# A change to a kernel

A Trainium2 kernel in Tile for eight cores. Each change is traced through the code before it is run; then its result is given, and at the end why.

## The inputs

From the reference program:

~~~python
kernel_name = 'mk_decoder_postln_d1_seqx_r8_79df36'
~~~

The reference program's inputs, by name, type and shape, before any split over the cores:

~~~text
x: bfloat16 [1, 1024, 128]
ctx_1024: bfloat16 [1, 6404, 128]
L0_attn_Wu: bfloat16 [128, 128]
L0_attn_bu: bfloat16 [128]
L0_attn_Wv: bfloat16 [128, 128]
L0_attn_bv: bfloat16 [128]
L0_attn_W1: bfloat16 [64, 64]
L0_attn_b1: bfloat16 [64]
L0_attn_W2: bfloat16 [64, 64]
L0_attn_b2: bfloat16 [64]
L0_attn_W3: bfloat16 [64, 128]
L0_attn_b3: bfloat16 [128]
L0_attn_Wo: bfloat16 [128, 128]
L0_attn_bo: bfloat16 [128]
L0_xattn_ln_l_w: bfloat16 [128]
L0_xattn_ln_l_b: bfloat16 [128]
L0_xattn_ln_c_w: bfloat16 [128]
L0_xattn_ln_c_b: bfloat16 [128]
L0_xattn_Wq: bfloat16 [128, 1024]
L0_xattn_Wkv: bfloat16 [128, 2048]
L0_xattn_Wo: bfloat16 [1024, 128]
L0_xattn_bo: bfloat16 [128]
L0_ffn_Wr: bfloat16 [8, 128]
L0_ffn_We: bfloat16 [8, 128, 128]
~~~

## The kernel

This version passes the check below.

~~~python
import math
import ml_dtypes
import numpy as np
import concourse.bass as bass
import concourse.tile as tile
from concourse import mybir
from concourse.kernels.custom_comms.mesh import tile_mesh_einops_device
BF = mybir.dt.bfloat16
F32 = mybir.dt.float32
ACT = mybir.ActivationFunctionType
ALU = mybir.AluOpType
AX = mybir.AxisListType
ENG = mybir.EngineType
C8 = ("core_a", "core_b", "hbm")
GROUPS = [list(range(8))]
EPS = 1e-5
CAP = 385
E11 = float(np.exp(11.0))
EM11 = float(np.exp(-11.0))
def input_shard_spec():
    return {
        "L0_attn_Wu": (None, C8),
        "L0_attn_bu": (C8,),
        "L0_attn_Wv": (None, C8),
        "L0_attn_bv": (C8,),
        "L0_attn_W3": (None, C8),
        "L0_attn_b3": (C8,),
        "L0_xattn_Wq": (None, C8),
        "L0_xattn_Wo": (C8, None),
    }
def _tables():
    bf = ml_dtypes.bfloat16
    L, E = 1024, 64
    pos = np.arange(L, dtype=np.float64)[:, None]
    div = np.exp(np.arange(0, E, 2, dtype=np.float64) * -(math.log(10000.0) / E))
    pe = np.zeros((L, E))
    pe[:, 0::2] = np.sin(pos * div)
    pe[:, 1::2] = np.cos(pos * div)
    peT = pe.T.astype(np.float32)
    hi = peT.astype(bf)
    lo = (peT - hi.astype(np.float32)).astype(bf)
    pe_hl = np.concatenate([hi, lo], 0)
    th = np.pi * (2 * np.arange(128) + 1) / 256.0
    r = np.arange(128)
    t = np.arange(256)
    fwd = np.concatenate([np.cos(np.outer(r, th)), -np.sin(np.outer(r, th))], 1)
    inv = np.concatenate([np.cos(np.outer(th, t)), -np.sin(np.outer(th, t))], 1) / 128.0
    eye = np.eye(128)
    cen = eye - 1.0 / 128
    up = np.triu(np.ones((128, 128)), 1)
    sel = np.tile(np.eye(16), (8, 1))
    sel2 = np.zeros((128, 12))
    sel2[:24] = np.tile(np.eye(12), (2, 1))
    dec = np.exp(-0.01 * (np.arange(8)[None, :] * 128 + np.arange(128)[:, None])).astype(np.float32)
    dhi = dec.astype(bf)
    dlo = (dec - dhi.astype(np.float32)).astype(bf)
    ca = np.concatenate([eye, fwd, dhi, dlo], 1).astype(np.float32).astype(bf)
    cb = np.concatenate([inv, cen, up, sel, sel2], 1).astype(np.float32).astype(bf)
    return pe_hl, ca, cb
def kernel(tc, ins, outs):
    nc = tc.nc
    out = outs[0]
    pe_np, ca_np, cb_np = _tables()
    pe_d = nc.inline_tensor(pe_np, name="tab_pe")
    ca_d = nc.inline_tensor(ca_np, name="tab_ca")
    cb_d = nc.inline_tensor(cb_np, name="tab_cb")
    pid = nc.partition_id()
    with (
        tc.sbuf_pool(name="const", bufs=1) as cp,
        tc.sbuf_pool(name="work", bufs=1) as wp,
        tc.sbuf_pool(name="ptile", bufs=7) as pp,
        tc.sbuf_pool(name="ep", bufs=2) as ep,
        tc.psum_pool(name="psS", bufs=2) as psS,
        tc.psum_pool(name="psO", bufs=1) as psO,
        tc.psum_pool(name="psM", bufs=2) as psM,
        tc.manual_schedule(engines={ENG.PE, ENG.Activation, ENG.DVE}),
    ):
        def bank():
            return psM.tile([128, 512], F32, name="m", tag="m")
        def bankb():
            return psM.tile([128, 1024], BF, name="mb", tag="m")
        def obank():
            return psO.tile([128, 512], F32, name="oda"), psO.tile([128, 512], F32, name="odb")
        def sbank():
            return psS.tile([128, 2, 512], F32, name="S", tag="S")
        mm = nc.tensor.matmul
        V, A = nc.vector, nc.scalar
        pe = cp.tile([128, 1024], BF, name="pe")
        ca = cp.tile([128, 400], BF, name="ca")
        cb = cp.tile([128, 796], BF, name="cb")
        x_nat = cp.tile([128, 8, 128], BF, name="x_nat")
        cx = cp.tile([128, 6, 128], BF, name="cx")
        cxe = cp.tile([128, 2, 128], BF, name="cxe")
        cxt = cp.tile([4, 128], BF, name="cxt")
        w1 = cp.tile([128, 64], BF, name="w1")
        w2 = cp.tile([128, 64], BF, name="w2")
        w3 = cp.tile([128, 16], BF, name="w3")
        b12 = cp.tile([128, 2], BF, name="b12")
        wuv = cp.tile([128, 32], BF, name="wuv")
        row = cp.tile([1, 48], BF, name="row")
        colsb = cp.tile([128, 6], BF, name="colsb")
        dec = cp.tile([128, 8], F32, name="dec")
        wo1 = cp.tile([128, 128], BF, name="wo1")
        wq = cp.tile([128, 128], BF, name="wq")
        wkv = cp.tile([128, 2, 1024], BF, name="wkv")
        wkvo = cp.tile([128, 2, 128], BF, name="wkvo")
        wo2 = cp.tile([128, 128], BF, name="wo2")
        wr_n = cp.tile([8, 128], BF, name="wr_n")
        we = cp.tile([128, 8, 128], BF, name="we")
        ctx = ins["ctx_1024"][0]
        def rowload(eng, a, n, name):
            eng.dma_start(row[0:1, a : a + n], ins[name][:].unsqueeze(0))
        def colload(eng, dst, name):
            eng.dma_start(dst, ins[name][:].unsqueeze(1))
        def dup(eng, dst, name, n):
            src = ins[name][:, :] if n > 1 else ins[name][:].unsqueeze(1)
            eng.dma_start(dst, src.unsqueeze(0).to_broadcast([2, 64, n]))
        nc.sync.dma_start(pe[:], pe_d[:, :])
        dup(nc.scalar, w1[:], "L0_attn_W1", 64)
        dup(nc.scalar, b12[:, 0:1], "L0_attn_b1", 1)
        nc.sync.dma_start(x_nat[:], ins["x"][0].rearrange("(p a) d -> p a d", a=8))
        nc.sync.dma_start(ca[:], ca_d[:, :])
        dup(nc.sync, w2[:], "L0_attn_W2", 64)
        dup(nc.sync, b12[:, 1:2], "L0_attn_b2", 1)
        nc.sync.dma_start(wuv[:, 0:16], ins["L0_attn_Wu"][:, :])
        nc.sync.dma_start(wuv[:, 16:32], ins["L0_attn_Wv"][:, :])
        nc.sync.dma_start(cx[:], ctx[bass.ds(pid * 768, 768), :].rearrange("(p j) d -> p j d", j=6))
        wkv_v = ins["L0_xattn_Wkv"][:, :].rearrange("d (g n) -> d g n", g=2)
        dup(nc.gpsimd, w3[:], "L0_attn_W3", 16)
        rowload(nc.gpsimd, 0, 16, "L0_attn_bu")
        rowload(nc.gpsimd, 16, 16, "L0_attn_bv")
        rowload(nc.gpsimd, 32, 16, "L0_attn_b3")
        colload(nc.sync, colsb[:, 3:4], "L0_xattn_ln_c_w")
        colload(nc.sync, colsb[:, 4:5], "L0_xattn_ln_c_b")
        nc.sync.dma_start(wkv[:], wkv_v)
        nc.sync.dma_start(cb[:], cb_d[:, :])
        nc.sync.dma_start(wo1[:], ins["L0_attn_Wo"][:, :])
        nc.sync.dma_start(wq[:], ins["L0_xattn_Wq"][:, :])
        colload(nc.sync, colsb[:, 0:1], "L0_attn_bo")
        colload(nc.sync, colsb[:, 1:2], "L0_xattn_ln_l_w")
        colload(nc.sync, colsb[:, 2:3], "L0_xattn_ln_l_b")
        colload(nc.sync, colsb[:, 5:6], "L0_xattn_bo")
        nc.sync.dma_start(cxe[:], ctx[6144:6400, :].rearrange("(p j) d -> p j d", j=2))
        nc.sync.dma_start(cxt[:], ctx[6400:6404, :])
        nc.sync.dma_start(wkvo[:], wkv_v[:, :, bass.ds(pid * 128, 128)])
        nc.sync.dma_start(wo2[:], ins["L0_xattn_Wo"][:, :])
        nc.sync.dma_start(wr_n[:], ins["L0_ffn_Wr"][:, :])
        ident = ca[:, 0:128]
        fwd = ca[:, 128:384]
        inv = cb[:, 0:512]
        cen = cb[:, 512:640]
        upm = cb[:, 640:768]
        sel = cb[:, 768:784]
        sel2 = cb[0:24, 784:796]
        A.preload_act_table_set("gelu_apprx_tanh_and_others")
        ones = cp.tile([128, 128], BF, name="ones")
        V.memset(ones[:], 1.0)
        w3z = cp.tile([128, 2, 16], BF, name="w3z")
        V.memset(w3z[:], 0.0)
        avg = cp.tile([128, 128], BF, name="avg")
        V.memset(avg[:], 1.0 / 128)
        epsb = cp.tile([128, 2], F32, name="epsb")
        V.memset(epsb[:, 0:1], EPS)
        V.memset(epsb[:, 1:2], EPS * EPS)
        mhalf = cp.tile([128, 16], F32, name="mhalf")
        V.memset(mhalf[:], -0.5)
        econ = cp.tile([128, 2], F32, name="econ")
        V.memset(econ[:], float(np.e))
        kTz = cp.tile([128, 4, 2, 128], BF, name="kTz")
        V.memset(kTz[:], 0.0)
        def prsqrt(o, i, R, n):
            nc.gpsimd.tensor_scalar(o, i, EPS, None, op0=ALU.add)
            nc.gpsimd.tensor_tensor(o, o, mhalf[0:R, 0:n], op=ALU.pow)
        def stats(srcs, mv_):
            R = mv_.shape[0]
            sts = [ep.tile([128, 6], F32, name=f"bst{j}") for j in range(len(srcs))]
            for st, src in zip(sts, srcs):
                V.bn_stats(st[0:R, :], src)
            for j, st in enumerate(sts):
                V.bn_aggr(mv_[:, j, :], st[0:R, :])
        mvs = [wp.tile([128, 2, 2], F32, name=f"mv{h}") for h in range(3)]
        crs = [wp.tile([128, 2], F32, name=f"crs{h}") for h in range(3)]
        cns = [wp.tile([128, 2, 128], BF, name=f"cn{h}") for h in range(3)]
        cTs = [cp.tile([128, 256], BF, name=f"cT{h}") for h in range(3)]
        def cstat(h):
            stats([cx[:, 2 * h + j, :] for j in range(2)], mvs[h])
            prsqrt(crs[h][:], mvs[h][:, :, 1], 128, 2)
        def cnorm(h, eng):
            for j in range(2):
                eng.tensor_scalar(cns[h][:, j, :], cx[:, 2 * h + j, :], mvs[h][:, j, 0:1], crs[h][:, j : j + 1], op0=ALU.subtract, op1=ALU.mult)
        def ctransp(h):
            ps = bankb()
            for j in range(2):
                nc.tensor.transpose(ps[:, j * 128 : j * 128 + 128], cns[h][:, j, :], ident)
            A.activation(cTs[h][:], ps[:, 0:256], ACT.Identity, bias=cols[:, 4:5], scale=cols[:, 3:4])
        kvS = [cp.tile([128, 8, 512], BF, name=f"kvS{h}") for h in range(3)]
        kvR = [cp.tile([128, 8, 512], BF, name=f"kvR{h}") for h in range(3)]
        def kv_unit(h, u, bk, eng):
            if u < 4:
                for g in range(2):
                    c0 = (2 * u + g) * 128
                    mm(bk[:, 256 * g : 256 * g + 256], wkv[:, 0, c0 : c0 + 128], cTs[h][:], start=True, stop=True, skip_group_check=True)
                dst = kvS[h][:, 2 * u : 2 * u + 2, 0:256]
                src = bk.rearrange("p (s c) -> p s c", s=2)
            else:
                j, q = divmod(u - 4, 2)
                mm(bk, cTs[h][:, 128 * j : 128 * j + 128], wkv[:, 1, q * 512 : q * 512 + 512], start=True, stop=True, skip_group_check=True)
                dst = kvS[h][:, 4 * q : 4 * q + 4, 256 + 128 * j : 384 + 128 * j]
                src = bk.rearrange("p (s c) -> p s c", s=4)
            eng(dst, src)
        def kv_send(h):
            tile_mesh_einops_device(tc, kvR[h][:], kvS[h][:], rearrange="R p S f -> S p R f", replica_groups=GROUPS, stream=f"c{h}")
        b12f = cp.tile([128, 2], F32, name="b12f")
        V.tensor_copy(b12f[:, 0:1], b12[:, 0:1])
        sc1 = sbank()
        for hf in range(2):
            hs = slice(64 * hf, 64 * hf + 64)
            mm(sc1[hs, 0, :], w1[:], pe[:, hf * 512 : hf * 512 + 512], start=True, stop=True, skip_group_check=True)
        h1 = wp.tile([128, 512], BF, name="h1")
        A.activation(h1[:], sc1[:, 0, :], ACT.Gelu_apprx_tanh, bias=b12f[:, 0:1])
        xT = cp.tile([128, 1024], BF, name="xT")
        xTv = xT[:].rearrange("d (p a) -> d a p", a=8)
        px = [bankb(), bankb()]
        pxv = [t[:, 0:512].rearrange("d (a p) -> d a p", a=4) for t in px]
        for i in range(4):
            nc.tensor.transpose(pxv[0][:, i, :], x_nat[:, i, :], ident)
        V.tensor_copy(xTv[:, 0:4, :], pxv[0])
        V.tensor_copy(b12f[:, 1:2], b12[:, 1:2])
        for hf in range(2):
            hs = slice(64 * hf, 64 * hf + 64)
            mm(sc1[hs, 1, :], w2[hs, :], h1[hs, :], start=True, stop=True, skip_group_check=True)
        for i in range(4, 8):
            nc.tensor.transpose(pxv[1][:, i - 4, :], x_nat[:, i, :], ident)
        V.tensor_copy(xTv[:, 4:8, :], pxv[1])
        V.tensor_tensor(dec[:], ca[:, 384:392], ca[:, 392:400], op=ALU.add)
        for hf in range(2):
            V.tensor_copy(w3z[64 * hf : 64 * hf + 64, hf, :], w3[64 * hf : 64 * hf + 64, :])
        h2 = wp.tile([128, 512], BF, name="h2")
        A.activation(h2[:], sc1[:, 1, :], ACT.Gelu_apprx_tanh, bias=b12f[:, 1:2])
        A.preload_act_table_set("natural_log_exp_and_others")
        oda, odb = obank()
        pu = oda[:, 0:256].rearrange("p (a c) -> p a c", a=8)
        mm(pu, ones[0:1, :], row[0:1, 0:32].unsqueeze(1).to_broadcast([1, 8, 32]), start=True, stop=False, skip_group_check=True)
        for tb in range(8):
            mm(pu[:, tb, :], xT[:, tb * 128 : tb * 128 + 128], wuv[:], start=False, stop=True, skip_group_check=True)
        vb = wp.tile([128, 8, 16], BF, name="vb")
        V.tensor_copy(vb[:], pu[:, :, 16:32])
        sc2 = sbank()
        ph = sc2[:, 0, 0:128].rearrange("p (a c) -> p a c", a=8)
        mm(ph, ones[0:1, :], row[0:1, 32:48].unsqueeze(1).to_broadcast([1, 8, 16]), start=True, stop=False, skip_group_check=True)
        for tb in range(8):
            mm(ph[:, tb, :], h2[:, (tb % 4) * 128 : (tb % 4) * 128 + 128], w3z[:, tb // 4, :], start=False, stop=True, skip_group_check=True)
        hd = wp.tile([128, 8, 16], BF, name="hd")
        V.tensor_tensor(hd[:], ph, dec[:].unsqueeze(2).to_broadcast([128, 8, 16]), op=ALU.mult)
        def spectrum(bk, src):
            pv = bk.rearrange("p (b a c) -> p b a c", b=2, a=8)
            for ri in range(2):
                mm(pv[:, ri], fwd[:, ri * 128 : ri * 128 + 128], src, start=True, stop=True, skip_group_check=True)
            return pv
        pv = spectrum(odb[:, 0:256], vb[:])
        sc3 = sbank()
        pvh = spectrum(sc3[:, 0, 0:256], hd[:])
        vri = wp.tile([128, 2, 8, 16], BF, name="vri")
        vsw = wp.tile([128, 2, 8, 16], BF, name="vsw")
        hri = wp.tile([128, 2, 8, 16], BF, name="hri")
        V.tensor_copy(vri[:], pv)
        A.copy(hri[:], pvh)
        A.activation(vsw[:, 0], pv[:, 1], ACT.Copy, scale=-1.0)
        A.copy(vsw[:, 1], pv[:, 0])
        ub = wp.tile([128, 8, 16], F32, name="ub")
        A.copy(ub[:], pu[:, :, 0:16])
        cols = cp.tile([128, 6], F32, name="cols")
        A.copy(cols[:, 3:5], colsb[:, 3:5])
        cstat(0)
        py = bank()
        pyv = py[:, 0:256].rearrange("p (b a c) -> p b a c", b=2, a=8)
        AC, VC = A.copy, V.tensor_copy
        kva, kvb_ = sbank(), sbank()
        kbs = [oda[:], odb[:], kva[:, 0, :], kvb_[:, 0, :]]
        for k in range(8):
            for w, src in ((0, vri), (1, vsw)):
                n = 8 - k
                t = wp.tile([128, 2, 8, 16], BF, name=f"t{w}{k}")
                hb = hri[:, w, k, :].unsqueeze(1).unsqueeze(1).to_broadcast([128, 2, n, 16])
                V.tensor_tensor(t[:, :, 0:n, :], src[:, :, 0:n, :], hb, op=ALU.mult)
                mm(pyv[:, :, k:8, :], ident, t[:, :, 0:n, :], start=(k == 0 and w == 0), stop=(k == 7 and w == 1), skip_group_check=True)
            if k == 2:
                cnorm(0, V)
                ctransp(0)
            if k >= 6:
                kv_unit(0, k - 6, kbs[k - 6], AC)
        ys = wp.tile([128, 2, 8, 16], BF, name="ys")
        V.tensor_copy(ys[:], pyv)
        kv_unit(0, 2, kbs[2], AC)
        cstat(1)
        ps = bank()
        pc = ps[:, 0:128].rearrange("p (a c) -> p a c", a=8)
        for ri in range(2):
            mm(pc, inv[:, ri * 256 : ri * 256 + 128], ys[:, ri], start=(ri == 0), stop=False, skip_group_check=True)
        for ri in range(2):
            mm(pc[:, 1:8, :], inv[:, ri * 256 + 128 : ri * 256 + 256], ys[:, ri, 0:7, :], start=False, stop=(ri == 1), skip_group_check=True)
        yb = wp.tile([128, 8, 16], BF, name="yb")
        V.tensor_tensor(yb[:], pc, ub[:], op=ALU.mult)
        kv_unit(0, 3, kbs[3], AC)
        cstat(2)
        ysend = wp.tile([16, 1024], BF, name="ysend")
        pt = bankb()
        for tb in range(8):
            nc.tensor.transpose(pt[0:16, tb * 128 : tb * 128 + 128], yb[:, tb, :], ident)
        V.tensor_copy(ysend[:, 0:512], pt[0:16, 0:512])
        kv_unit(0, 4, kbs[0], AC)
        A.copy(ysend[:, 512:1024], pt[0:16, 512:1024])
        yT = cp.tile([128, 1024], BF, name="yT")
        tile_mesh_einops_device(tc, yT[:], ysend[:], repeat="R c n -> S (R c) n", replica_groups=GROUPS, stream="y")
        for u in range(5, 8):
            kv_unit(0, u, kbs[u % 4], AC)
        kv_send(0)
        cnorm(1, V)
        ctransp(1)
        V.tensor_copy(cols[:, 0:3], colsb[:, 0:3])
        wm = wp.tile([128, 1], F32, name="wm")
        V.tensor_reduce(wm[:], wo1[:], axis=AX.X, op=ALU.add)
        wqf = cp.tile([128, 128], BF, name="wqf")
        V.tensor_scalar(wqf[:], wq[:], cols[:, 1:2], 0.125, op0=ALU.mult, op1=ALU.mult)
        wmn = wp.tile([128, 128], BF, name="wmn")
        V.tensor_scalar(wmn[:], avg[:], wm[:], -1.0, op0=ALU.mult, op1=ALU.mult)
        ps = bank()
        mm(ps[:, 0:1], wq[:], colsb[:, 2:3], start=True, stop=True, skip_group_check=True)
        mm(ps[:, 1:2], cen, colsb[:, 0:1], start=True, stop=True, skip_group_check=True)
        mm(ps[:, 2:3], cen, colsb[:, 5:6], start=True, stop=True, skip_group_check=True)
        bcol = cp.tile([128, 3], F32, name="bcol")
        V.tensor_copy(bcol[:], ps[:, 0:3])
        V.tensor_scalar(bcol[:, 0:1], bcol[:, 0:1], 0.125, None, op0=ALU.mult)
        b_q, b_o1, b_o2 = [bcol[:, i : i + 1] for i in range(3)]
        kv_unit(1, 0, kbs[0], AC)
        kv_unit(1, 1, kbs[1], VC)
        cnorm(2, V)
        ctransp(2)
        for u in range(2, 5):
            kv_unit(1, u, kbs[u % 4], VC if u % 2 else AC)
        x1 = cp.tile([128, 1024], F32, name="x1")
        qT = cp.tile([128, 1024], BF, name="qT")
        def zmm(dst, sl):
            mm(dst, cen, xT[:, sl], start=True, stop=False)
            mm(dst, wo1[:], yT[:, sl], start=False, stop=False)
            mm(dst, wmn[:], yT[:, sl], start=False, stop=True)
        s0 = slice(0, 256)
        pzb, pvb = bank(), bank()
        pz, pvar = pzb[:, 0:256], pvb[:, 0:256]
        zmm(pz, s0)
        sq = ep.tile([128, 256], BF, name="sq1")
        A.activation(sq[:], pz, ACT.Square, bias=b_o1)
        mm(pvar, avg[:], sq[:], start=True, stop=True)
        kv_unit(1, 5, kbs[1], VC)
        l2 = ep.tile([128, 256], F32, name="l2")
        A.activation(l2[:], pvar, ACT.Ln, bias=epsb[:, 1:2], scale=1.0 + EPS)
        A.activation(l2[:], l2[:], ACT.Exp, scale=-0.5)
        lat = ep.tile([128, 256], BF, name="lat")
        V.scalar_tensor_tensor(lat[:], pz, b_o1, l2[:], op0=ALU.add, op1=ALU.mult)
        zt = sbank()
        mm(zt[:, 0, 0:256], wqf[:], lat[:], start=True, stop=True)
        l1 = ep.tile([128, 256], F32, name="l1")
        A.activation(l1[:], pvar, ACT.Ln, bias=epsb[:, 0:1])
        A.activation(l1[:], l1[:], ACT.Exp, scale=-0.5)
        V.tensor_scalar(qT[:, s0], zt[:, 0, 0:256], b_q, None, op0=ALU.add)
        kv_unit(1, 6, oda[:], AC)
        kv_unit(1, 7, odb[:], VC)
        kv_send(1)
        wrT = cp.tile([128, 8], BF, name="wrT")
        vT = cp.tile([128, 128], BF, name="vT")
        Pt = cp.tile([128, 2, 256], BF, name="Pt")
        kE = cp.tile([128, 256], BF, name="kE")
        vE = cp.tile([128, 2, 128], BF, name="vE")
        def bg_kv():
            V.scalar_tensor_tensor(x1[:, s0], pz, b_o1, l1[:], op0=ALU.add, op1=ALU.mult)
            yield 0, 396
            for u in range(8):
                kv_unit(2, u, bank()[:], VC)
                yield (1 if u % 2 else 0), 600
            kv_send(2)
        def bg_first():
            mve = wp.tile([128, 2, 2], F32, name="mve")
            mvt = wp.tile([4, 1, 2], F32, name="mvt")
            stats([cxe[:, j, :] for j in range(2)], mve)
            stats([cxt[:]], mvt)
            rse = wp.tile([128, 2], F32, name="rse")
            prsqrt(rse[:], mve[:, :, 1], 128, 2)
            rst = wp.tile([4, 1], F32, name="rst")
            prsqrt(rst[:], mvt[:, :, 1], 4, 1)
            yield 1, 850
            zs = wp.tile([128, 768], F32, name="zs")
            sqr = wp.tile([128, 768], BF, name="sqr")
            V.memset(we[:, 0, 0:2], 0.0)
            nc.sync.dma_start(we[:], ins["L0_ffn_We"][:, :, :].rearrange("e d f -> d e f"))
            for c in range(3):
                cs = slice(256 * c, 256 * c + 256)
                ps = bank()
                zmm(ps[:, 0:256], slice(256 + 256 * c, 512 + 256 * c))
                V.tensor_scalar(zs[:, cs], ps[:, 0:256], b_o1, None, op0=ALU.add)
                V.tensor_tensor(sqr[:, cs], zs[:, cs], zs[:, cs], op=ALU.mult)
                yield 1, 730
            ps = bank()
            for b in range(6):
                mm(ps[:, b : b + 1], sqr[:, 128 * b : 128 * b + 128], avg[:, 0:1], start=True, stop=True, skip_group_check=True)
            rr = wp.tile([128, 12], F32, name="rr")
            V.tensor_scalar(rr[:, 0:6], ps[:, 0:6], 1.0 + EPS, EPS * EPS, op0=ALU.mult, op1=ALU.add)
            V.tensor_scalar(rr[:, 6:12], ps[:, 0:6], EPS, None, op0=ALU.add)
            nc.gpsimd.tensor_tensor(rr[:], rr[:], mhalf[:, 0:12], op=ALU.pow)
            cne = wp.tile([128, 2, 128], BF, name="cne")
            for j in range(2):
                V.tensor_scalar(cne[:, j, :], cxe[:, j, :], mve[:, j, 0:1], rse[:, j : j + 1], op0=ALU.subtract, op1=ALU.mult)
            cnt = wp.tile([4, 128], BF, name="cnt")
            V.tensor_scalar(cnt[:], cxt[:], mvt[:, 0, 0:1], rst[:], op0=ALU.subtract, op1=ALU.mult)
            yield 1, 850
            psb = bankb()
            for j in range(2):
                nc.tensor.transpose(psb[:, 128 * j : 128 * j + 128], cne[:, j, :], ident)
            nc.tensor.transpose(psb[:, 256:260], cnt[:], ca[0:4, 0:4])
            nc.tensor.transpose(psb[:, 264:272], wr_n[:], ca[0:8, 0:8])
            cTe = wp.tile([128, 260], BF, name="cTe")
            V.tensor_scalar(cTe[:], psb[:, 0:260], cols[:, 3:4], cols[:, 4:5], op0=ALU.mult, op1=ALU.add)
            V.tensor_copy(wrT[:], psb[:, 264:272])
            yield 1, 450
            ps = bank()
            mm(ps[:, 0:260], wkvo[:, 0, :], cTe[:], start=True, stop=True, skip_group_check=True)
            V.tensor_copy(kE[:], ps[:, 0:256])
            for p in range(4):
                for h in range(2):
                    hs = slice(64 * h, 64 * h + 64)
                    V.tensor_copy(kTz[hs, p, h, 32 * p : 32 * p + 4], ps[hs, 256:260])
            yield 1, 850
            ps = bank()
            for j in range(2):
                mm(ps[:, 128 * j : 128 * j + 128], cTe[:, 128 * j : 128 * j + 128], wkvo[:, 1, :], start=True, stop=True, skip_group_check=True)
            for p in range(4):
                mm(ps[32 * p : 32 * p + 4, 256:384], cTe[:, 256:260], wkvo[:, 1, :], start=True, stop=True, skip_group_check=True)
            V.tensor_copy(vE[:], ps[:, 0:256].rearrange("p (j c) -> p j c", j=2))
            for p in range(4):
                V.tensor_copy(vT[32 * p : 32 * p + 4, :], ps[32 * p : 32 * p + 4, 256:384])
            yield 1, 1000
            rhl = wp.tile([128, 24], BF, name="rhl")
            V.tensor_copy(rhl[:, 0:12], rr[:])
            V.tensor_tensor(rhl[:, 12:24], rr[:], rhl[:, 0:12], op=ALU.subtract)
            yield 1, 200
            ps = bankb()
            nc.tensor.transpose(ps[0:24, 0:128], rhl[:], ident)
            rT = wp.tile([24, 128], BF, name="rT")
            V.tensor_copy(rT[:], ps[0:24, 0:128])
            yield 1, 130
            latr = wp.tile([128, 768], BF, name="latr")
            for c in range(3):
                cs = slice(256 * c, 256 * c + 256)
                ps = bank()
                for w in range(2):
                    for b in range(2):
                        k = 6 * w + 2 * c + b
                        mm(ps[:, w * 256 + b * 128 : w * 256 + b * 128 + 128], sel2[:, k : k + 1].to_broadcast([24, 128]), rT[:], start=True, stop=True, skip_group_check=True)
                V.tensor_tensor(latr[:, cs], zs[:, cs], ps[:, 0:256], op=ALU.mult)
                V.tensor_tensor(x1[:, 256 + 256 * c : 512 + 256 * c], zs[:, cs], ps[:, 256:512], op=ALU.mult)
                yield 1, 700
                ps = bank()
                mm(ps[:, 0:256], wqf[:], latr[:, cs], start=True, stop=True)
                V.tensor_scalar(qT[:, 256 + 256 * c : 512 + 256 * c], ps[:, 0:256], b_q, None, op0=ALU.add)
                yield 1, 400
            ps = bank()
            pst = ps[:].rearrange("k (h q) -> k h q", h=2)
            for h in range(2):
                for p in range(4):
                    mm(pst[:, h, :], kTz[:, p, h, :], qT[:, 256 * p : 256 * p + 256], start=(p == 0), stop=(p == 3), skip_group_check=True)
            yield 1, 0
            A.activation(Pt[:], pst, ACT.Exp)
            yield 1, 0
            V.tensor_scalar(Pt[:], Pt[:], E11, EM11, op0=ALU.min, op1=ALU.max)
        masks = cp.tile([128, 8, 8], BF, name="masks")
        NQ = 256
        def epilogue(p, os, last):
            G = V if last else nc.gpsimd
            qs = slice(p * NQ, p * NQ + NQ)
            ld = ep.tile([128, NQ], F32, name="ld")
            on = ep.tile([128, NQ], BF, name="on")
            if last:
                A.activation(ld[:], os[:, 1, :], ACT.Ln)
                A.activation(ld[:], ld[:], ACT.Exp, scale=-1.0)
            else:
                for g in range(4):
                    gs = slice(g * 64, g * 64 + 64)
                    V.reciprocal(ld[:, gs], os[:, 1, gs])
                    yield 0, 540
            V.tensor_tensor(on[:], os[:, 0, :], ld[:], op=ALU.mult)
            yield 1, 340
            ps = bank()
            mm(ps[:, 0:NQ], wo2[:], on[:], start=True, stop=True)
            pout = ep.tile([128, NQ], BF, name="pout")
            V.tensor_copy(pout[:], ps[:, 0:NQ])
            rs = ep.tile([128, NQ], BF, name="rs")
            tile_mesh_einops_device(tc, rs[:], pout[:], rearrange="R (S a) n -> S (R a) n", replica_groups=GROUPS, stream="e")
            yield 4, 340
            ps = bank()
            mm(ps[0:16, 0:NQ], sel, rs[:], start=True, stop=True)
            a16 = ep.tile([16, NQ], BF, name="a16")
            V.tensor_copy(a16[:], ps[0:16, 0:NQ])
            at = ep.tile([128, NQ], BF, name="at")
            tile_mesh_einops_device(tc, at[:], a16[:], repeat="R c n -> S (R c) n", replica_groups=GROUPS, stream="e")
            yield 4, 340
            ps = bank()
            mm(ps[:, 0:NQ], cen, at[:], start=True, stop=True)
            zc = ep.tile([128, NQ], F32, name="zc")
            V.scalar_tensor_tensor(zc[:], ps[:, 0:NQ], b_o2, x1[:, qs], op0=ALU.add, op1=ALU.add)
            yield 0, 400
            zh = ep.tile([128, NQ], BF, name="zh")
            V.tensor_copy(zh[:], zc[:])
            zl = ep.tile([128, NQ], BF, name="zl")
            V.tensor_tensor(zl[:], zc[:], zh[:], op=ALU.subtract)
            sq = ep.tile([128, NQ], BF, name="sq2")
            if last:
                A.activation(sq[:], zc[:], ACT.Square)
            else:
                yield 0, 540
                V.tensor_tensor(sq[:], zh[:], zh[:], op=ALU.mult)
            yield 1, 200
            ps = bank()
            lgp = ps[:, 256:274]
            for i in range(2):
                ts = slice(i * 128, i * 128 + 128)
                mm(lgp[:, 8 * i : 8 * i + 8], zh[:, ts], wrT[:], start=(i == 0), stop=False, skip_group_check=True)
                mm(lgp[:, 8 * i : 8 * i + 8], zl[:, ts], wrT[:], start=False, stop=True, skip_group_check=True)
                mm(lgp[:, 16 + i : 17 + i], sq[:, ts], avg[:, 0:1], start=False, stop=True, skip_group_check=True)
                mm(ps[:, ts], zh[:, ts], ident, start=False, stop=False, skip_group_check=True)
                mm(ps[:, ts], zl[:, ts], ident, start=False, stop=True, skip_group_check=True)
            lg = ep.tile([128, 18], F32, name="lg")
            V.tensor_copy(lg[:], lgp)
            rsd = ep.tile([128, 2], F32, name="rsd")
            if last:
                A.activation(rsd[:], lg[:, 16:18], ACT.Ln, bias=epsb[:, 0:1])
                A.activation(rsd[:], rsd[:], ACT.Exp, scale=-0.5)
            else:
                prsqrt(rsd[:], lg[:, 16:18], 128, 2)
            lgv = lg[:, 0:16].rearrange("p (a e) -> p a e", a=2)
            m8 = ep.tile([128, 2, 8], F32, name="m8")
            for i in range(2):
                V.max(m8[:, i, :], lgv[:, i, :])
            mk = masks[:, 2 * p : 2 * p + 2, :]
            V.tensor_tensor(mk, lgv, m8[:, :, 1:2].to_broadcast([128, 2, 8]), op=ALU.is_ge)
            mk1 = ep.tile([128, 2, 8], F32, name="mk1")
            V.tensor_tensor(mk1[:], lgv, m8[:, :, 0:1].to_broadcast([128, 2, 8]), op=ALU.is_ge)
            dm = ep.tile([128, 2], F32, name="dm")
            G.tensor_tensor(dm[:], m8[:, :, 1], m8[:, :, 0], op=ALU.subtract)
            G.tensor_tensor(dm[:], dm[:], rsd[:], op=ALU.mult)
            if last:
                A.activation(dm[:], dm[:], ACT.Exp)
            else:
                G.tensor_tensor(dm[:], econ[:], dm[:], op=ALU.pow)
            yield 1, 550
            pp_ = ps[:, 288:304].rearrange("p (a e) -> p a e", a=2)
            mm(pp_, upm, mk, start=False, stop=False, skip_group_check=True)
            for j in range(2 * p):
                mm(pp_, ones[:], masks[:, j : j + 1, :].to_broadcast([128, 2, 8]), start=False, stop=False, skip_group_check=True)
            mm(pp_[:, 1, :], ones[:], masks[:, 2 * p, :], start=False, stop=True, skip_group_check=True)
            kp = ep.tile([128, 2, 8], F32, name="kp")
            V.scalar_tensor_tensor(kp[:], pp_, float(CAP) - 0.5, mk, op0=ALU.is_lt, op1=ALU.mult)
            acc = ep.tile([128, 2, 128], F32, name="acc")
            V.tensor_copy(acc[:], ps[:, 0:256].rearrange("p (a f) -> p a f", a=2))
            yield 2, 420
            dn = ep.tile([128, 2], F32, name="dn")
            V.tensor_scalar(dn[:], dm[:], 1.0, None, op0=ALU.add)
            V.reciprocal(dn[:], dn[:])
            V.tensor_scalar(dm[:], dn[:], -1.0, 1.0, op0=ALU.mult, op1=ALU.add)
            V.tensor_tensor(dn[:], dn[:], dm[:], op=ALU.subtract)
            yield 0, 560
            wt = ep.tile([128, 2, 8], F32, name="wt")
            V.tensor_tensor(wt[:], mk1[:], dn[:].unsqueeze(2).to_broadcast([128, 2, 8]), op=ALU.mult)
            V.tensor_tensor(wt[:], wt[:], dm[:].unsqueeze(2).to_broadcast([128, 2, 8]), op=ALU.add)
            V.tensor_tensor(wt[:], wt[:], kp[:], op=ALU.mult)
            yield 1, 500
            for g in range(2):
                pxs = [bank(), bank()]
                for i in range(2):
                    mm(pxs[i][:], zh[:, i * 128 : i * 128 + 128], we[:, g * 4 : g * 4 + 4, :].rearrange("d e f -> d (e f)"), start=True, stop=True)
                for e in range(4):
                    for i in range(2):
                        V.scalar_tensor_tensor(
                            acc[:, i, :], pxs[i][:, e * 128 : e * 128 + 128], wt[:, i, g * 4 + e : g * 4 + e + 1], acc[:, i, :], op0=ALU.mult, op1=ALU.add
                        )
                    yield (1 if e == 3 else 0), 530
            mv2 = ep.tile([128, 2, 2], F32, name="mv2")
            sts = [ep.tile([128, 6], F32, name=f"bst2{i}") for i in range(2)]
            for i in range(2):
                V.bn_stats(sts[i][:], acc[:, i, :])
            for i in range(2):
                V.bn_aggr(mv2[:, i, :], sts[i][:])
            rs3 = ep.tile([128, 2], F32, name="rs3")
            G.tensor_tensor(rs3[:], mv2[:, :, 1], rsd[:], op=ALU.mult)
            G.tensor_tensor(rs3[:], rs3[:], rsd[:], op=ALU.mult)
            if last:
                A.activation(rs3[:], rs3[:], ACT.Ln, bias=epsb[:, 0:1])
                A.activation(rs3[:], rs3[:], ACT.Exp, scale=-0.5)
            else:
                prsqrt(rs3[:], rs3[:], 128, 2)
            G.tensor_tensor(rs3[:], rs3[:], rsd[:], op=ALU.mult)
            yield 3, 600
            ob = ep.tile([128, 2, 128], BF, name="ob")
            for i in range(2):
                V.tensor_scalar(ob[:, i, :], acc[:, i, :], mv2[:, i, 0:1], rs3[:, i : i + 1], op0=ALU.subtract, op1=ALU.mult)
            nc.sync.dma_start(out[0, qs, :].rearrange("(a p) f -> p a f", p=128), ob[:])
            yield 1, 520
        def ktile(s):
            if s >= 48:
                return kE[:, 128 * (s - 48) : 128 * (s - 48) + 128], vE[:, s - 48, :]
            h, t = divmod(s, 16)
            r, j = divmod(t, 2)
            return kvR[h][:, r, 128 * j : 128 * j + 128], kvR[h][:, r, 256 + 128 * j : 384 + 128 * j]
        def qk(i):
            p, b = divmod(i, 25)
            S = psS.tile([128, 2, 2, NQ], F32, name="S", tag="S")
            for j in range(2):
                kt = ktile(b * 2 + j)[0]
                for c in range(2):
                    for h in range(2):
                        hs = slice(64 * h, 64 * h + 64)
                        mm(S[64 * c : 64 * c + 64, h, j, :], kt[hs, 64 * c : 64 * c + 64], qT[hs, p * NQ : p * NQ + NQ], start=True, stop=True, skip_group_check=True)
            return S
        ods = {0: None}
        def av(i):
            p, b = divmod(i, 25)
            if b == 0:
                ods[p] = [t[:].rearrange("p (o n) -> p o n", o=2) for t in obank()]
            od, P = ods[p], Ps.pop(i)
            for j in range(2):
                s = b * 2 + j
                vt = ktile(s)[1]
                for oi in range(2):
                    for rh in range(2):
                        rs_ = slice(64 * rh, 64 * rh + 64)
                        for h in range(2):
                            w = vt[rs_, 64 * h : 64 * h + 64] if oi == 0 else ones[rs_, 0:64]
                            mm(od[rh][64 * h : 64 * h + 64, oi, :], w, P[rs_, h, j, :], start=(s == 0 and oi == 0), stop=(s == 49 and rh == 1), skip_group_check=True)
            if b == 24:
                ts = slice(32 * p, 32 * p + 4)
                for oi in range(2):
                    for h in range(2):
                        w = vT[ts, 64 * h : 64 * h + 64] if oi == 0 else ones[ts, 0:64]
                        mm(od[0][64 * h : 64 * h + 64, oi, :], w, Pt[ts, h, :], start=False, stop=True, skip_group_check=True)
        def evac(p):
            od = ods[p]
            o1 = ep.tile([128, 2, NQ], F32, name="o1")
            V.tensor_copy(o1[:], od[1])
            os = ep.tile([128, 2, NQ], F32, name="os")
            V.tensor_tensor(os[:], od[0], o1[:], op=ALU.add)
            return os
        N, LAG = 100, 3
        Ss = {0: qk(0), 1: qk(1)}
        Ps = {}
        bgs = [[bg_kv(), 0], [bg_first(), 1]]
        pending = []
        hold = False
        credit = 0
        def av_next():
            k = pending.pop(0)
            av(k)
            if k % 25 == 24:
                p = k // 25
                return p, evac(p)
            return None
        for i in range(N):
            P = pp.tile([128, 2, 2, NQ], BF, name="P")
            A.activation(P[:], Ss.pop(i)[:], ACT.Exp)
            V.tensor_scalar(P[:], P[:], E11, EM11, op0=ALU.min, op1=ALU.max)
            Ps[i] = P
            credit = min(credit + 600, 900)
            for b in list(bgs):
                while credit > 0 and b[1] <= i:
                    try:
                        w, c = next(b[0])
                        b[1] = i + w
                        credit -= c
                    except StopIteration:
                        bgs.remove(b)
                        break
            if i + 2 < N:
                Ss[i + 2] = qk(i + 2)
            if i >= LAG:
                pending.append(i - LAG)
            if hold:
                hold = False
            else:
                for _ in range(2):
                    if pending:
                        done = av_next()
                        if done:
                            bgs.append([epilogue(*done, False), i + 2])
                            credit -= 1200
                            hold = True
                            break
        pending += range(N - LAG, N)
        print("left", [(b[1]) for b in bgs])
        while pending:
            done = av_next()
        while bgs:
            for _ in bgs.pop(0)[0]:
                pass
        for _ in epilogue(*done, True):
            pass
~~~

## The check

Each version is built for the chip and then run in the instruction-level simulator with its race detector on. The run must end, and the outputs must be finite and agree with the reference within bounds. A version can fail by a data race, a semaphore race, a deadlock, NaN or inf, wrong values, a read of memory that it has not written, or a refusal by the build. The simulator fills memory that was never written with NaN and refuses most reads of bytes that still belong to an earlier tile. Tile gives a tile its slot at its first write; tiles of one tag take their slots in the order in which the code first writes them, while other ready work may be reordered; a deadlock over slots is found when the kernel is built. The race detector takes semaphore waits and drains, with what follows from them, as order. Queue order serves between TensorE's matmuls and transposes, except in the row-tile case below; on another engine it does not order a compute instruction's write after an earlier compute instruction's read, whatever the distance. It also counts as data races, when nothing orders them, two engines on one PSUM bank and 32-partition quadrant, reads included; two matmuls from different row tiles of one tiling mode into one bank and quadrant; and two Pool instructions in which different Q7 cores both read or both write the same 16 partitions, the cores being counted from each operand's start partition. A wait on an engine's compute instruction covers its earlier compute instructions. Most reads of SBUF or PSUM bytes last written under another tensor's name are refused, padding included.

## Change 1, to the kernel above

~~~diff
--- before.py
+++ after.py
@@ -118,18 +118,18 @@
         nc.sync.dma_start(pe[:], pe_d[:, :])
         dup(nc.scalar, w1[:], "L0_attn_W1", 64)
         dup(nc.scalar, b12[:, 0:1], "L0_attn_b1", 1)
+        dup(nc.scalar, w2[:], "L0_attn_W2", 64)
         nc.sync.dma_start(x_nat[:], ins["x"][0].rearrange("(p a) d -> p a d", a=8))
         nc.sync.dma_start(ca[:], ca_d[:, :])
-        dup(nc.sync, w2[:], "L0_attn_W2", 64)
-        dup(nc.sync, b12[:, 1:2], "L0_attn_b2", 1)
-        nc.sync.dma_start(wuv[:, 0:16], ins["L0_attn_Wu"][:, :])
-        nc.sync.dma_start(wuv[:, 16:32], ins["L0_attn_Wv"][:, :])
-        nc.sync.dma_start(cx[:], ctx[bass.ds(pid * 768, 768), :].rearrange("(p j) d -> p j d", j=6))
-        wkv_v = ins["L0_xattn_Wkv"][:, :].rearrange("d (g n) -> d g n", g=2)
+        dup(nc.gpsimd, b12[:, 1:2], "L0_attn_b2", 1)
         dup(nc.gpsimd, w3[:], "L0_attn_W3", 16)
         rowload(nc.gpsimd, 0, 16, "L0_attn_bu")
         rowload(nc.gpsimd, 16, 16, "L0_attn_bv")
         rowload(nc.gpsimd, 32, 16, "L0_attn_b3")
+        nc.sync.dma_start(cx[:], ctx[bass.ds(pid * 768, 768), :].rearrange("(p j) d -> p j d", j=6))
+        nc.sync.dma_start(wuv[:, 0:16], ins["L0_attn_Wu"][:, :])
+        nc.sync.dma_start(wuv[:, 16:32], ins["L0_attn_Wv"][:, :])
+        wkv_v = ins["L0_xattn_Wkv"][:, :].rearrange("d (g n) -> d g n", g=2)
         colload(nc.sync, colsb[:, 3:4], "L0_xattn_ln_c_w")
         colload(nc.sync, colsb[:, 4:5], "L0_xattn_ln_c_b")
         nc.sync.dma_start(wkv[:], wkv_v)
@@ -153,6 +153,8 @@
         sel = cb[:, 768:784]
         sel2 = cb[0:24, 784:796]
         A.preload_act_table_set("gelu_apprx_tanh_and_others")
+        kTz = cp.tile([128, 4, 2, 128], BF, name="kTz")
+        V.memset(kTz[:], 0.0)
         ones = cp.tile([128, 128], BF, name="ones")
         V.memset(ones[:], 1.0)
         w3z = cp.tile([128, 2, 16], BF, name="w3z")
@@ -166,8 +168,9 @@
         V.memset(mhalf[:], -0.5)
         econ = cp.tile([128, 2], F32, name="econ")
         V.memset(econ[:], float(np.e))
-        kTz = cp.tile([128, 4, 2, 128], BF, name="kTz")
-        V.memset(kTz[:], 0.0)
+        warm = bank()
+        for _ in range(7):
+            mm(warm[:], ones[:], kTz[:].rearrange("p a b c -> p (a b c)")[:, 0:512], start=True, stop=True, skip_group_check=True)
         def prsqrt(o, i, R, n):
             nc.gpsimd.tensor_scalar(o, i, EPS, None, op0=ALU.add)
             nc.gpsimd.tensor_tensor(o, o, mhalf[0:R, 0:n], op=ALU.pow)
@@ -188,11 +191,14 @@
         def cnorm(h, eng):
             for j in range(2):
                 eng.tensor_scalar(cns[h][:, j, :], cx[:, 2 * h + j, :], mvs[h][:, j, 0:1], crs[h][:, j : j + 1], op0=ALU.subtract, op1=ALU.mult)
-        def ctransp(h):
+        def ctransp(h, eng=None):
             ps = bankb()
             for j in range(2):
                 nc.tensor.transpose(ps[:, j * 128 : j * 128 + 128], cns[h][:, j, :], ident)
-            A.activation(cTs[h][:], ps[:, 0:256], ACT.Identity, bias=cols[:, 4:5], scale=cols[:, 3:4])
+            if eng is None:
+                A.activation(cTs[h][:], ps[:, 0:256], ACT.Identity, bias=cols[:, 4:5], scale=cols[:, 3:4])
+            else:
+                eng.tensor_scalar(cTs[h][:], ps[:, 0:256], cols[:, 3:4], cols[:, 4:5], op0=ALU.mult, op1=ALU.add)
         kvS = [cp.tile([128, 8, 512], BF, name=f"kvS{h}") for h in range(3)]
         kvR = [cp.tile([128, 8, 512], BF, name=f"kvR{h}") for h in range(3)]
         def kv_unit(h, u, bk, eng):
@@ -209,7 +215,7 @@
                 src = bk.rearrange("p (s c) -> p s c", s=4)
             eng(dst, src)
         def kv_send(h):
-            tile_mesh_einops_device(tc, kvR[h][:], kvS[h][:], rearrange="R p S f -> S p R f", replica_groups=GROUPS, stream=f"c{h}")
+            tile_mesh_einops_device(tc, kvR[h][:], kvS[h][:], rearrange="R p S f -> S p R f", replica_groups=GROUPS, stream=f"c{h % 2}")
         b12f = cp.tile([128, 2], F32, name="b12f")
         V.tensor_copy(b12f[:, 0:1], b12[:, 0:1])
         sc1 = sbank()
@@ -226,43 +232,44 @@
             nc.tensor.transpose(pxv[0][:, i, :], x_nat[:, i, :], ident)
         V.tensor_copy(xTv[:, 0:4, :], pxv[0])
         V.tensor_copy(b12f[:, 1:2], b12[:, 1:2])
+        V.tensor_tensor(dec[:], ca[:, 384:392], ca[:, 392:400], op=ALU.add)
         for hf in range(2):
             hs = slice(64 * hf, 64 * hf + 64)
             mm(sc1[hs, 1, :], w2[hs, :], h1[hs, :], start=True, stop=True, skip_group_check=True)
         for i in range(4, 8):
             nc.tensor.transpose(pxv[1][:, i - 4, :], x_nat[:, i, :], ident)
         V.tensor_copy(xTv[:, 4:8, :], pxv[1])
-        V.tensor_tensor(dec[:], ca[:, 384:392], ca[:, 392:400], op=ALU.add)
         for hf in range(2):
             V.tensor_copy(w3z[64 * hf : 64 * hf + 64, hf, :], w3[64 * hf : 64 * hf + 64, :])
         h2 = wp.tile([128, 512], BF, name="h2")
         A.activation(h2[:], sc1[:, 1, :], ACT.Gelu_apprx_tanh, bias=b12f[:, 1:2])
         A.preload_act_table_set("natural_log_exp_and_others")
+        sc2 = sbank()
+        ph = sc2[:, 0, 0:128].rearrange("p (a c) -> p a c", a=8)
+        for tb in range(8):
+            mm(ph[:, tb, :], h2[:, (tb % 4) * 128 : (tb % 4) * 128 + 128], w3z[:, tb // 4, :], start=(tb == 0), stop=False, skip_group_check=True)
+        mm(ph, ones[0:1, :], row[0:1, 32:48].unsqueeze(1).to_broadcast([1, 8, 16]), start=False, stop=True, skip_group_check=True)
+        hd = wp.tile([128, 8, 16], BF, name="hd")
+        V.tensor_tensor(hd[:], ph, dec[:].unsqueeze(2).to_broadcast([128, 8, 16]), op=ALU.mult)
         oda, odb = obank()
         pu = oda[:, 0:256].rearrange("p (a c) -> p a c", a=8)
-        mm(pu, ones[0:1, :], row[0:1, 0:32].unsqueeze(1).to_broadcast([1, 8, 32]), start=True, stop=False, skip_group_check=True)
         for tb in range(8):
-            mm(pu[:, tb, :], xT[:, tb * 128 : tb * 128 + 128], wuv[:], start=False, stop=True, skip_group_check=True)
+            mm(pu[:, tb, :], xT[:, tb * 128 : tb * 128 + 128], wuv[:], start=(tb == 0), stop=False, skip_group_check=True)
+        mm(pu, ones[0:1, :], row[0:1, 0:32].unsqueeze(1).to_broadcast([1, 8, 32]), start=False, stop=True, skip_group_check=True)
         vb = wp.tile([128, 8, 16], BF, name="vb")
         V.tensor_copy(vb[:], pu[:, :, 16:32])
-        sc2 = sbank()
-        ph = sc2[:, 0, 0:128].rearrange("p (a c) -> p a c", a=8)
-        mm(ph, ones[0:1, :], row[0:1, 32:48].unsqueeze(1).to_broadcast([1, 8, 16]), start=True, stop=False, skip_group_check=True)
-        for tb in range(8):
-            mm(ph[:, tb, :], h2[:, (tb % 4) * 128 : (tb % 4) * 128 + 128], w3z[:, tb // 4, :], start=False, stop=True, skip_group_check=True)
-        hd = wp.tile([128, 8, 16], BF, name="hd")
-        V.tensor_tensor(hd[:], ph, dec[:].unsqueeze(2).to_broadcast([128, 8, 16]), op=ALU.mult)
         def spectrum(bk, src):
             pv = bk.rearrange("p (b a c) -> p b a c", b=2, a=8)
             for ri in range(2):
                 mm(pv[:, ri], fwd[:, ri * 128 : ri * 128 + 128], src, start=True, stop=True, skip_group_check=True)
             return pv
-        pv = spectrum(odb[:, 0:256], vb[:])
         sc3 = sbank()
         pvh = spectrum(sc3[:, 0, 0:256], hd[:])
+        pv = spectrum(odb[:, 0:256], vb[:])
         vri = wp.tile([128, 2, 8, 16], BF, name="vri")
         vsw = wp.tile([128, 2, 8, 16], BF, name="vsw")
         hri = wp.tile([128, 2, 8, 16], BF, name="hri")
+        cstat(0)
         V.tensor_copy(vri[:], pv)
         A.copy(hri[:], pvh)
         A.activation(vsw[:, 0], pv[:, 1], ACT.Copy, scale=-1.0)
@@ -271,7 +278,6 @@
         A.copy(ub[:], pu[:, :, 0:16])
         cols = cp.tile([128, 6], F32, name="cols")
         A.copy(cols[:, 3:5], colsb[:, 3:5])
-        cstat(0)
         py = bank()
         pyv = py[:, 0:256].rearrange("p (b a c) -> p b a c", b=2, a=8)
         AC, VC = A.copy, V.tensor_copy
@@ -316,7 +322,7 @@
             kv_unit(0, u, kbs[u % 4], AC)
         kv_send(0)
         cnorm(1, V)
-        ctransp(1)
+        ctransp(1, V)
         V.tensor_copy(cols[:, 0:3], colsb[:, 0:3])
         wm = wp.tile([128, 1], F32, name="wm")
         V.tensor_reduce(wm[:], wo1[:], axis=AX.X, op=ALU.add)
@@ -334,10 +340,8 @@
         b_q, b_o1, b_o2 = [bcol[:, i : i + 1] for i in range(3)]
         kv_unit(1, 0, kbs[0], AC)
         kv_unit(1, 1, kbs[1], VC)
+        kv_unit(1, 2, kbs[2], AC)
         cnorm(2, V)
-        ctransp(2)
-        for u in range(2, 5):
-            kv_unit(1, u, kbs[u % 4], VC if u % 2 else AC)
         x1 = cp.tile([128, 1024], F32, name="x1")
         qT = cp.tile([128, 1024], BF, name="qT")
         def zmm(dst, sl):
@@ -351,7 +355,8 @@
         sq = ep.tile([128, 256], BF, name="sq1")
         A.activation(sq[:], pz, ACT.Square, bias=b_o1)
         mm(pvar, avg[:], sq[:], start=True, stop=True)
-        kv_unit(1, 5, kbs[1], VC)
+        kv_unit(1, 3, kbs[3], VC)
+        kv_unit(1, 4, kbs[0], VC)
         l2 = ep.tile([128, 256], F32, name="l2")
         A.activation(l2[:], pvar, ACT.Ln, bias=epsb[:, 1:2], scale=1.0 + EPS)
         A.activation(l2[:], l2[:], ACT.Exp, scale=-0.5)
@@ -363,8 +368,9 @@
         A.activation(l1[:], pvar, ACT.Ln, bias=epsb[:, 0:1])
         A.activation(l1[:], l1[:], ACT.Exp, scale=-0.5)
         V.tensor_scalar(qT[:, s0], zt[:, 0, 0:256], b_q, None, op0=ALU.add)
-        kv_unit(1, 6, oda[:], AC)
-        kv_unit(1, 7, odb[:], VC)
+        kv_unit(1, 5, odb[:], AC)
+        kv_unit(1, 6, oda[:], VC)
+        kv_unit(1, 7, odb[:], AC)
         kv_send(1)
         wrT = cp.tile([128, 8], BF, name="wrT")
         vT = cp.tile([128, 128], BF, name="vT")
@@ -373,7 +379,8 @@
         vE = cp.tile([128, 2, 128], BF, name="vE")
         def bg_kv():
             V.scalar_tensor_tensor(x1[:, s0], pz, b_o1, l1[:], op0=ALU.add, op1=ALU.mult)
-            yield 0, 396
+            ctransp(2, V)
+            yield 1, 750
             for u in range(8):
                 kv_unit(2, u, bank()[:], VC)
                 yield (1 if u % 2 else 0), 600
~~~

### Trace

**Step 1. Hunks in order.**
- DMA block: `w2` moves to the scalar queue, `b12[:, 1:2]` to gpsimd. The `cx`, `wuv` and `row` loads are reordered and `wkv_v` is defined later.
- `kTz` and its memset move up.
- `warm = bank()` is new: seven matmuls into a psM tile of tag `m`.
- `ctransp` gains an `eng` path using `tensor_scalar`.
- `kv_send` uses streams `c0`, `c1`, `c0`.
- `dec` moves up. The `ph` and `pu` groups swap places, and in each the bias matmul goes last.
- `pvh` is issued before `pv`, and `cstat(0)` moves up.
- `ctransp(1, V)` replaces the ScalarE form. `ctransp(2)` moves into `bg_kv`.
- The units of `kv_unit(1, ...)` change place and engine.
- `bg_kv`'s first yield becomes `yield 1, 750` in place of `yield 0, 396`.

**Step 2. Loads.** Does any consumer lose its writer? `w2`, `b12`, `row`, `wuv` and `cx` each keep a DMA traced before their first reader. `wkv_v` is still defined before `nc.sync.dma_start(wkv[:], wkv_v)`. Nothing is lost.

**Step 3. Warm matmuls.** `ones` and `kTz` are both memset above the loop. The view `"p a b c -> p (a b c)"` has 4·2·128 = 1024 columns, of which 512 are taken, giving one 2 KiB bank of fp32. Nothing reads `warm`, so its slot is free after its last matmul. The order is `warm`, `px[0]`, then `px[1]` in the slot of `warm`, with both users on TensorE. `bg_first` later writes `kTz` with `V.tensor_copy`, a write after the PE read that Tile tracks. No fault here.

**Step 4. Bias last in `ph` and `pu`.** Does `start=(tb == 0)` lose columns? The first matmul clears the bank's written bits and overwrites columns 0–15 of `ph`. For tb = 1 to 7 the bits are clear, so each matmul overwrites its own 16 columns and sets them. The bias then finds all 128 columns set and adds. `pu` does the same with 32 columns per block. This matches the Trainium skill's PSUM page: `first_mm` clears bits over the whole bank, and a matmul without it overwrites where the bit is clear. The sums are right.

**Step 5. psS rotation and engine order.** `sc1`, `sc2`, `sc3` use two slots. `sc3` waits for the release of `sc1`, whose last reader is the `h2` activation. In DVE order `hd` comes before `vb`, and in PE order `ph`, `pu`, `pvh`, `pv`. `pvh` needs `hd` and `pv` needs `vb`, both traced earlier, so no cycle forms. `cstat(0)` needs `cx` and `mhalf`, both already written.

**Step 6. `ctransp` on VectorE.** The operands are one PSUM input, two fp32 `[128,1]` scalars from `cols[:, 3:5]`, and an SBUF output. These are legal, and `A.copy(cols[:, 3:5], ...)` is earlier. `cTs[2]` is written in `bg_kv` before its first `kv_unit(2, ...)`. Its bank can take the slot of `pvb`, last read by `l1`, or of `pzb`, released by the `x1` instruction just above it.

**Step 7. Units of half 1.** Units 0 to 7 still each occur once, before `kv_send(1)`. The repeated uses of `odb` for units 5 and 7 are dependencies inside one tile, which Tile serializes. This raises nothing.

**Step 8. Stream `c0` used twice.** The transfers for h = 0 and h = 2 use different `kvR` and `kvS` tiles. The mesh helper's body is not printed, so its semaphore handling cannot be judged; stream `e` already carries several transfers.

**Step 9. The new yield.** Does the slower `bg_kv` delay anything past its reader? The credit rule is `credit = min(credit + 600, 900)`, and a generator runs while `credit > 0 and b[1] <= i`. Run for `bg_kv`:
- i=0: 600 − 750 = −150, and `b[1]` = 1.
- i=1: 450, u0, −150. From here each i runs one unit; u7 runs at i=8, with `b[1]` = 9.
- i=9: 450, `kv_send(2)` and StopIteration; then `bg_first` starts, 450 − 850 = −400.

`kvR[2]` is first read by `qk(16)`, traced at i=14, so that one is in time.

**Step 10. `bg_first` onward**, credit before and after:
- i=10: 200, zmm 0, −530. i=11: 70, zmm 1, −660. i=12: −60, nothing. i=13: 540, zmm 2, −190.
- i=14: 410, `rr`, −440. i=15: 160, `cTe`, −290. i=16: 310, `kE`, −540. i=17: 60, `vE` and `vT`, −940. i=18: −340, nothing.
- i=19: 260, `rhl`, 60, stopped by `b[1]` = 20. i=20: 660, `rT`, 530.
- i=21: 900, `latr` 0, 200. i=22: 800, `qT[:, 256:512]`, 400. i=23: 900, `latr` 1, 200. i=24: 800, `qT` 2, 400. i=25: 900, `latr` 2, 200. i=26: 800, `qT` 3, 400.
- i=27: 900, the `pst` matmuls, `yield 1, 0`, `b[1]` = 28.
- i=28: `A.activation(Pt[:], pst, ACT.Exp)`. i=29: the clip.

`qk(24)` is traced at i=22, after `kE` at 16. `qk(25)` is traced at i=23, after `qT[:, 256:512]` at 22. Both hold. `Pt` remains.

**Step 11. When `Pt` is read.** `if i >= LAG: pending.append(i - LAG)` with LAG = 3 appends 0 at i=3. Up to two entries are drained per trip, so the list empties each time and `av(i-3)` runs at i. `hold` becomes true only after an index with `k % 25 == 24`, so it is false until then. At i=27 `av(24)` runs, with b = 24, and issues `mm(od[0][...], w, Pt[ts, h, :], ...)`. The background loop of i=27 has done only the `pst` matmuls. The first write to `Pt`, the Exp, is traced at i=28.

**Step 12. Check against the version before.** There i=0 runs `x1` (204 left) and u0 (−396); u7 falls at i=7, and `bg_first` starts at i=8 with 204 − 850 = −646. Then zmm runs at 10, 11, 12, `rr` at 13, `cTe` at 15, `kE` at 16, `vE` at 17, `rhl` at 18, `rT` at 19, the pairs at 20–25, `pst` at 26, and Exp at 27. The background loop precedes `av_next` in the same trip, so Exp came just before `av(24)`. The margin was zero trips, and the change costs one.

**Step 13. Consequence.** Tile takes dependencies from traced order, so the read at i=27 has no producer. `Pt` has `bufs=1`, a single name and no earlier write or memset. The later Exp becomes a write after that read and cannot supply it. All four tail matmul sets of `av(24)` meet this, on every core and every schedule.

**Step 14. Weighing.** The shared `c0` stream is unproven but only possible. The read of `Pt` before its first write is certain. Met as a read of a tile without written bytes, at build or in simulation, it precedes any NaN reaching an output. The forecast is a failure by reading unwritten memory.

Verdict before the run: it reads memory that it has not written, or goes out of bounds (chance of passing: 4 in 100).

### Result

The version read memory that it had not written, or went out of bounds.

~~~text
concourse.bass_interp.WorkerFailure: Worker process crashed during simulation: 1 (exit code 1), 2 (exit code 1), 3 (exit code 1), 4 (exit code 1), 5 (exit code 1), 6 (exit code 1), 7 (exit code 1), 8 (exit code 1)
Worker 1 raised RuntimeError: Attempt to read data for sbuf tensor Pt_496 (id: 102) accessed memory that's uninitialized
(The other workers' errors are in this exception's `raised`, and on stderr.)
~~~

## Trying a fix

Steps 11 to 13 found this fault: `Pt_496` in the message is the `Pt` tile that `av(24)` reads at i=27, before the Exp at i=28. A repair must trace Exp, and preferably the clip, before that read; the two zero-cost yields do so without retiming `bg_kv`.

~~~diff
--- before.py
+++ after.py
@@ -475,7 +475,7 @@
                 for p in range(4):
                     mm(pst[:, h, :], kTz[:, p, h, :], qT[:, 256 * p : 256 * p + 256], start=(p == 0), stop=(p == 3), skip_group_check=True)
-            yield 1, 0
+            yield 0, 0
             A.activation(Pt[:], pst, ACT.Exp)
-            yield 1, 0
+            yield 0, 0
             V.tensor_scalar(Pt[:], Pt[:], E11, EM11, op0=ALU.min, op1=ALU.max)
         masks = cp.tile([128, 8, 8], BF, name="masks")
~~~

At i=27 the credit is 900, so the `pst` matmuls, the Exp and the clip all run in one background loop, before `av(24)`. Their inputs come from i=16 and i=26 at the latest. Credit, pool slots and the start of the epilogue stay as they were. The remaining risk is a fault that the first one hid, chiefly the second transfer on stream `c0`, whose helper is not printed. Chance of passing: 84 in 100.

The patched version passed the check.

The patched version passed; it was not run on a chip. The run confirms that tracing Exp and clip at i=27, ahead of `av(24)`, cures the read of unwritten bytes. The whole of change 1 is kept. It gives up spreading Exp and clip over separate trips, and the tail matmuls now wait for both. The margin is still zero trips: if the `pst` matmuls, and with them the Exp, came one trip later, the fault would be back. A delay earlier in either generator need not move them, since saved credit can absorb it, so the trips have to be recounted.

## Why change 1 failed

The deciding rule, from how Tile builds dependencies, is that they follow the traced order: a read traced before the tile's first write has no producer to wait for. Before the change `yield 0, 396` in `bg_kv` protected the read, by letting `bg_first` start at i=8.

A chip would be harmed too (not run): the tail rows of p = 0 would use whatever bytes `Pt` held.

The trace in hindsight. Steps 9 to 13 decided it. The trips and credit values in steps 9, 10 and 12 hold when recounted.

Step 12 stops at Exp and omits that the older version's clip came at i=28, one trip after the read; the patched version traces the clip at i=27, before it.

Step 14 left open whether build or simulation would object; the simulation did.

Step 8 rested on the unprinted mesh helper. The shared stream `c0` was only a doubt, and the patched version keeps it and passes, so this check does not object to it there. The moved loads, the bias-last groups, the warm matmuls and the VectorE `ctransp` likewise remain in the patched version, though no run tested any of them alone.

To carry over. When a change alters a cost or wait in a credit-driven generator that emits instructions at trace time, recount the trip at which each tile is first written against the trip that traces its first read, down to the last yields.
